# A change to a kernel

A Trainium2 kernel in raw Bass. Each change is traced through the code before it is run; then its result is given, and at the end why.

## The inputs

From the reference program:

~~~python
kernel_name = 'mk_flamingo_gated_d1_seqx_r4_fb8cf6'
~~~

The reference program's inputs, by name, type and shape:

~~~text
x: float32 [16, 256, 512]
ctx_2048: float32 [16, 256, 512]
g_xattn: float32 [1]
g_ffn: float32 [1]
L0_xattn_ssm_kernel: float32 [32, 512]
L0_xattn_D: float32 [32]
L0_ffn_conv_w: float32 [512, 2]
L0_ffn_Wq: float32 [512, 256]
L0_ffn_Wk: float32 [512, 256]
L0_ffn_Wv: float32 [512, 512]
L0_ffn_Wg: float32 [512, 512]
L0_ffn_router_w: float32 [16, 32, 2]
L0_ffn_Wout: float32 [512, 512]
~~~

## The kernel

This version passes the check below. Parts that the changes do not touch are left out, as marked.

~~~python
from contextlib import ExitStack
import numpy as np
import concourse.bass as bass
from concourse import mybir
ALU = mybir.AluOpType
ACT = mybir.ActivationFunctionType
F32 = mybir.dt.float32
F32R = mybir.dt.float32r
AX_X = mybir.AxisListType.X
AX_XY = mybir.AxisListType.XY
P = 128
EPS = 1e-5
C_ID, C_MASK, C_RANK, C_COS, C_SIN, C_COLS = 0, 128, 256, 384, 400, 416
C_ANTI, C_CENTRE, C_IND, C_END = 416, 544, 672, 676
def view(ap, dims):
    return bass.AP(tensor=ap.tensor, offset=ap.offset, ap=[ap.ap[0]] + dims)
def can_wait(value):
    return not isinstance(value, int) or value > 0
def flamingo_gated_layer(nc, x, ctx_t, g_xattn, g_ffn, ssm_kernel, ssm_D, conv_w, Wq, Wk, Wv_t, Wg,
                         router_w, Wout, consts, out):
    NB, ROWS, L = x.shape
    HD = NB // 2
    NH = ROWS // HD
    CH = L // P
    RH, HDV, RATIO = router_w.shape
    DK = Wq.shape[1]
    HDK = DK // RH
    DV = RH * HDV
# ... lines 29 to 31 left out
    HALF = HD // 2 * NB
# ... lines 33 to 36 left out
    G0 = V0 + DV
    PROJ = G0 + DV
# ... lines 39 to 41 left out
    with ExitStack() as stack:
# ... lines 43 to 50 left out
        const = sb("const", C_COLS)
        w_all_p = parts("w_all", CH, PROJ)
        w_out_p = parts("w_out", CH, L)
        w_conv = sb("w_conv", CH, 2)
        gates = sb("gates", 2)
        d_tap = sb("d_tap", 1)
        minus_half = sb("minus_half", RH)
# ... lines 58 to 72 left out
        toep = stack.enter_context(nc.sbuf_tensor("toep", [P, 2, 2, L], F32R))
        z_terms = sb("z_terms", CH, 8 * ROW)
        x2 = sb("x2", 4, L)
# ... lines 76 to 87 left out
        ratio = sb("ratio", RH)
        eps_w = sb("eps_w", RH)
        o_var = sb("o_var", RH)
        o_ve = sb("o_ve", RH)
        o_rstd = sb("o_rstd", RH)
        setup = ExitStack()
        taps = setup_sb("taps", P + L)
        taps_p = setup.enter_context(nc.sbuf_tensor("taps_p", [P, 2, P + L], F32R))
# ... lines 96 to 98 left out
        router_h = setup_sb("router_h", CH, P // HDV)
        wv_t = setup_sb("wv_t", CH, L)
        w_qk = setup_sb("w_qk", CH, 2 * DK)
        w_g = setup_sb("w_g", CH, DV)
        w_out = setup_sb("w_out", CH, L)
        setup.close()
        toep_raw = z_terms[:, CH - 1, 0:L]
        anti = z_terms[:, CH - 1, L:L + P]
        d_first = z_terms[:, CH - 1, L + P:L + P + 1]
        y_raw = sb("y_raw", CH, P)
        z_sum = y_raw
        yT_p = parts("yT", CH, P)
        qk_sb = sb("qk_sb", 2 * RH, HDK)
        rot_a = sb("rot_a", 2 * RH, HDK)
        rot_b = sb("rot_b", 2 * RH, HDK)
        v_sb = sb("v_sb", DV)
        gate_sb = sb("gate_sb", DV)
        qke = sb("qke", 2 * RH, HDK, RATIO)
        qeT = sb("qeT", CH, P)
        keT = sb("keT", CH, P)
        out_sb = sb("out_sb", 2, L)
        gated = sb("gated", DV)
        oT = sb("oT", CH, P)
        o_sq = sb("o_sq", RH, HDV)
        gatedT_p = parts("gatedT", CH, P)
        att = sb("att", CH, CH, P)
        bank = [stack.enter_context(nc.psum_tensor(f"bank{i}", [P, 512], F32)) for i in range(8)]
        ident = const[:, C_ID:C_ID + P]
        mask = const[:, C_MASK:C_MASK + P]
        rank = const[:, C_RANK:C_RANK + P]
# ... lines 129 to 133 left out
        s_stored = [sem(f"s_stored{i}") for i in range(2)]
# ... lines 135 to 144 left out
        gatedT_ps, zT_ps, out_ps, logit_ps, q_ps, v_ps, g_ps, cnt_ps = (
            sem(n) for n in ("gatedT_ps", "zT_ps", "out_ps", "logit_ps", "q_ps", "v_ps", "g_ps", "cnt_ps"))
        conv_ps = [sem(f"conv_ps{i}") for i in range(CH)]
        qeT_ps, keT_ps, qT_ps, xo_ps, oT_ps, o_ps = (
            sem(n) for n in ("qeT_ps", "keT_ps", "qT_ps", "xo_ps", "oT_ps", "o_ps"))
        attn_ps = [sem(f"attn_ps{i}") for i in range(CH)]
        gatedT_high, y_cur, y_ready, th_ready, qk_copied, v_copied, gate_ready = (
            sem(n) for n in ("gatedT_high", "y_cur", "y_ready", "th_ready", "qk_copied", "v_copied", "gate_ready"))
        qeT_sb, keT_sb, qx_ready, oT_sb, o_squared = (
            sem(n) for n in ("qeT_sb", "keT_sb", "qx_ready", "oT_sb", "o_squared"))
# ... lines 155 to 157 left out
        rot_prod, rot_ready, rstd1_ready, rstd2_ready, o_rstd_ready = (
            sem(n) for n in ("rot_prod", "rot_ready", "rstd1_ready", "rstd2_ready", "o_rstd_ready"))
        kv_ready = [sem(f"kv_ready{i}") for i in range(CH)]
        mul_done = [sem(f"mul_done{i}") for i in range(CH)]
        mask_done = [sem(f"mask_done{i}") for i in range(CH)]
        y_low, gatedT_ready = sem("y_low"), sem("gatedT_ready")
        sum_done = [sem(f"sum_done{i}") for i in range(CH)]
        (mul_last, y_conv, out_ready, ad_ready, u_ready, th1_ready, rth1_ready, ratio_ready, eps_ready,
         qke_ready, bn1_done, mv1_done, ve1_ready, nmr1_ready, qn_ready, x2_ready, bn2_done, mv2_done,
         ve2_ready, nmr2_ready, z_ready, o_summed, o_ve_ready, o_gated, gated_ready) = (
            sem(n) for n in ("mul_last", "y_conv", "out_ready", "ad_ready", "u_ready", "th1_ready", "rth1_ready",
                             "ratio_ready", "eps_ready", "qke_ready", "bn1_done", "mv1_done", "ve1_ready",
                             "nmr1_ready", "qn_ready", "x2_ready", "bn2_done", "mv2_done", "ve2_ready",
                             "nmr2_ready", "z_ready", "o_summed", "o_ve_ready", "o_gated", "gated_ready"))
        FIRST, LAST = -2, NH
        def run(eng, step):
            def peeled(h):
                step(h // 2, h % 2, h % 4, 0 <= h - 1, 0 <= h < NH, 0 <= h + 1 < NH, h + 2 < NH)
            for h in range(FIRST, LAST + 1):
                peeled(h)
        SCORE_BANKS = (2, 4, 5, 3)
        V_BANKS = (4, 5, 6, 3)
        PASSES = ((0, 0), (0, 1), (1, 0))
        block = stack.enter_context(nc.Block())
        @block.sync
        def _(eng):
# ... lines 184 to 186 left out
            eng.dma_start(toep_raw, bass.AP(tensor=first.tensor, offset=first.offset + 1, ap=[[1, P], [1, L]])
# ... lines 188 to 191 left out
            eng.dma_start(taps[0:NH, :], ssm_kernel).then_inc(s_taps_in, 16)
            eng.dma_start(d_tap[0:NH, :], ssm_D.rearrange("(h a) -> h a", a=1)).then_inc(s_taps_in, 16)
            eng.dma_start(kx[:, 1, :, :], ctx_t[1]).then_inc(s_kx[1], 16)
            eng.wait_ge(taps_ready, 2)
            eng.dma_start(taps_dram.ap(), taps_p[0:NH, :, :].bitcast(F32)).then_inc(s_taps_out, 16)
            eng.wait_ge(s_taps_out, 16)
            def toeplitz(p, h):
                src = taps_dram.ap()[h, 0, :]
                src = bass.AP(tensor=src.tensor, offset=src.offset + 1, ap=[[1, P], [P + L, 2], [1, L]])
                eng.dma_start(toep[:, p, :, :].bitcast(F32), src).then_inc(s_toep[p], 16)
            def step(t, p, q, tail, back, front, pre):
                h = 2 * t + p
                if pre:
# ... lines 205 to 207 left out
                    if can_wait(h + 1):
# ... lines 209 to 212 left out
                if not isinstance(h, int) or -1 <= h < NH - 3:
                    if can_wait(h + 2):
                        eng.wait_ge(kv_made[CH - 1], h + 2)
                    eng.dma_start(kx[:, 1 - p, :, :], ctx_t[h + 3]).then_inc(s_kx[1 - p], 16)
                if tail:
                    eng.wait_ge(out_ready, h)
                    eng.dma_start(og[h - 1], out_sb[:, 1 - p, :]).then_inc(s_stored[1 - p], 16)
            run(eng, step)
            for p in range(2):
                eng.wait_ge(s_stored[p], 16 * (NH // 2))
        @block.tensor
        def _(eng):
            def transpose4(dst, src, last):
                for c in range(CH):
                    ins = nc.tensor.transpose(dst[:, c * P:(c + 1) * P], src(c), ident)
                ins.then_inc(last, 1)
            def transpose_sums(h1):
                for c in range(CH):
                    eng.wait_ge(sum_done[c], h1 + 1)
                    ins = nc.tensor.transpose(bank[2][:, c * P:(c + 1) * P], z_sum[:, c, :], ident)
                ins.then_inc(xo_ps, 1)
            def conv(p, lc, h1):
                for mc in range(lc + 1):
                    if lc == mc:
                        eng.wait_ge(kv_ready[mc], h1 + 1)
                    for i, (a, b) in enumerate(PASSES):
                        ins = nc.tensor.matmul(bank[lc % 2][:, :], toep[:, 1 - p, a, (lc - mc) * P:(lc - mc + 1) * P],
                                               kv_p[b][:, 1 - p, mc, 0:FULL],
                                               start=(mc == 0 and i == 0), stop=(mc == lc and i == len(PASSES) - 1))
                        if mc == lc and i == len(PASSES) - 1:
                            ins.then_inc(conv_ps[lc], 1)
            def conv_last(p, h1):
                eng.wait_ge(kv_ready[CH - 1], h1 + 1)
                both = bank[2][:, :].rearrange("p (k n) -> p k n", k=2)
                for diag in range(CH):
                    taps_block = slice(diag * P, (diag + 1) * P)
# ... lines 249 to 251 left out
                    ins = nc.tensor.matmul(both[:, 0, diag * HALF:CH * HALF], toep[:, 1 - p, 1, taps_block],
                                           kv_pair[:, 0, 1 - p, 0:CH - diag, FULL:FULL + HALF],
                                           start=False, stop=(diag == CH - 1), skip_group_check=True)
                ins.then_inc(conv_last_ps, 1)
            def project(dst, src_p, w_p, c0, cols, done, low_ready, value, passes=range(len(PASSES))):
                for i in passes:
                    a, b = PASSES[i]
                    if a == 1:
                        eng.wait_ge(low_ready, value)
                    for c in range(CH):
                        ins = nc.tensor.matmul(dst[:, 0:cols], src_p[a][:, c, :], w_p[b][:, c, c0:c0 + cols],
                                               start=(i == 0 and c == 0), stop=(i == len(PASSES) - 1 and c == CH - 1))
                        if i == len(PASSES) - 1 and c == CH - 1:
                            ins.then_inc(done, 1)
            def prepare_logit_weights():
                eng.wait_ge(s_wv, 16)
                eng.wait_ge(router_step, 2)
                n = P // HDV
                for c in range(CH):
                    for d in range(CH):
                        ins = nc.tensor.matmul(bank[7][:, c * RH + d * n:c * RH + (d + 1) * n], wv_t[:, d, c * P:(c + 1) * P],
                                               router_h[:, d, :], start=True, stop=True)
                ins.then_inc(logit_w_ps, 1)
            def prepare_value_weights():
                for c in range(CH):
                    for d in range(CH):
                        ins = nc.tensor.matmul(bank[V_BANKS[c]][:, d * P:(d + 1) * P], wv_t[:, d, c * P:(c + 1) * P],
                                               prep[:, 0:P], start=True, stop=True)
                    ins.then_inc(v_w_ps, 1)
            eng.wait_ge(s_consts, 16)
            def step(t, p, q, tail, back, front, pre):
                h = 2 * t + p
                def attention_output():
# ... lines 285 to 287 left out
                    for c in range(CH):
                        for r in range(CH):
                            i = CH * c + r
                            ins = nc.tensor.matmul(bank[4][r * HDV:(r + 1) * HDV, c * P:(c + 1) * P],
                                                   v_sb[:, i * HDV:(i + 1) * HDV], att[:, r, c, :], start=True, stop=True)
                    ins.then_inc(oT_ps, 1)
# ... lines 294 to 300 stand in the diff
                    for c in range(CH):
                        for r in range(CH):
                            rows = slice(r * 32, r * 32 + 32)
                            ins = nc.tensor.matmul(bank[SCORE_BANKS[r]][:, c * P:(c + 1) * P], keT[rows, c, :],
# ... lines 305 to 310 stand in the diff
                        eng.wait_ge(keT_sb, h)
                    else:
                        eng.wait_ge(logit_low, 1)
                    transpose4(bank[7], lambda c: z[:, c * P:(c + 1) * P], zT_ps)
                if front:
# ... lines 316 to 321 left out
                    if can_wait(h + 1):
                        eng.wait_ge(mul_done[2], h + 1)
                    conv(p, 0, h + 1)
                    if can_wait(h + 1):
                        eng.wait_ge(mul_done[3], h + 1)
# ... lines 327 to 338 stand in the diff
                    elif can_wait(h + 1):
                        eng.wait_ge(x2_ready, h + 1)
                    conv_last(p, h + 1)
                if back:
# ... lines 343 to 346 left out
                    if can_wait(h):
                        eng.wait_ge(mask_done[3], h)
                    project(bank[3], yT_p, w_all_p, 0, DK, q_ps, y_low, h + 1, passes=(0, 1))
                    if can_wait(h - 1):
                        eng.wait_ge(out_ready, h - 1)
                    project(bank[6], yT_p, w_all_p, K0, DK + RH, logit_ps, y_low, h + 1, passes=(0, 1))
                    project(bank[3], yT_p, w_all_p, 0, DK, q_ps, y_low, h + 1, passes=(2,))
                    project(bank[6], yT_p, w_all_p, K0, DK + RH, logit_ps, y_low, h + 1, passes=(2,))
                if front:
                    eng.wait_ge(mul_done[1], h + 2)
                    conv(p, 3, h + 1)
                if back:
                    eng.wait_ge(u_ready, h + 1)
                    eng.wait_ge(qk_copied, h + 1)
                    nc.tensor.matmul(bank[6][:, 0:RH], rank, u[:, 0, :], start=True, stop=True).then_inc(cnt_ps, 1)
                if pre and h != -1:
                    eng.wait_ge(qn_ready, h + 3)
                    if front:
                        eng.wait_ge(mul_last, h + 2)
                    transpose4(bank[2], lambda c: qn[:, c * P:(c + 1) * P], qT_ps)
                if back:
# ... lines 368 to 383 stand in the diff
                        eng.wait_ge(g_low, 1)
                    project(bank[5], yT_p, w_all_p, G0, DV, g_ps, y_low, h + 1)
                if front:
                    if pre and h != -1:
                        eng.wait_ge(qx_ready, h + 3)
                    transpose_sums(h + 1)
                if h == -1:
# ... lines 391 to 412 stand in the diff
        def _(eng):
            eng.dma_start(const[:, :], consts[:, 0:C_COLS]).then_inc(s_consts, 16)
            eng.dma_start(prep[:, :], consts[:, C_CENTRE:C_END]).then_inc(s_prep, 16)
            eng.dma_start(router[:, :, :], router_w.rearrange("h v r -> (h v) r").rearrange("(c p) r -> p c r", p=P)
                          ).then_inc(s_prep, 16)
            def round_weights(c0, cols, src, loaded, n, done):
                eng.wait_ge(loaded, 16 * n)
                eng.activation(w_all_p[0][:, :, c0:c0 + cols], src[:, :, :], ACT.Copy).then_inc(done, 1)
            def round_logit_weights():
                eng.wait_ge(logit_w_ps, 1)
                eng.activation(w_all_p[0][:, :, LOG0:V0], bank[7][:, 0:CH * RH].rearrange("p (c n) -> p c n", c=CH), ACT.Copy
                               ).then_inc(logit_high, 1)
            def round_value_weights(c):
                eng.wait_ge(v_w_ps, c + 1)
                eng.activation(w_all_p[0][:, c, V0:G0], bank[V_BANKS[c]][:, :], ACT.Copy).then_inc(v_high, 1)
            def output_weights_high():
                eng.wait_ge(s_wout, 16)
                eng.activation(w_out_p[0][:, :, :], w_out[:, :, :], ACT.Copy).then_inc(wout_high, 1)
            def extend(dst, src, done):
                psum = src[:, :].rearrange("p (c n) -> p c n", c=CH)
                eng.activation(dst[:, :, 0:ROW], psum, ACT.Copy)
                eng.activation(dst[:, :, ROW:EXT], psum[:, :, 0:EXT - ROW], ACT.Copy).then_inc(done, 1)
            def kv_round(p, c, h2):
                eng.wait_ge(kv_made[c], h2 + 1)
                if can_wait(h2 - 1):
                    eng.wait_ge(conv_ps[CH - 1], h2 - 1)
                    eng.wait_ge(conv_last_ps, h2 - 1)
# ... lines 440 to 445 stand in the diff
                    if can_wait(h):
                        eng.wait_ge(y_low, h)
                    for c in range(CH):
                        ins = eng.activation(y_raw[:, c, :], bank[7][:, c * P:(c + 1) * P], ACT.Copy,
                                             scale=w_conv[:, c, 1:2])
                    ins.then_inc(y_cur, 1)
                if pre:
                    kv_round(p, 0, h + 2)
                if first_step:
                    eng.dma_start(wv_t[:, :, :], Wv_t.rearrange("(c p) n -> p c n", p=P)).then_inc(s_wv, 16)
                    eng.wait_ge(raw_d, 1)
                    eng.activation(toep[:, 0, 0, :], toep_raw, ACT.Copy).then_inc(toep_high, 1)
                if tail:
                    eng.wait_ge(oT_ps, h)
                    if can_wait(h - 1):
                        eng.wait_ge(o_ps, h - 1)
                    eng.activation(oT[:, :, :], bank[4][:, :].rearrange("p (c n) -> p c n", c=CH), ACT.Copy
# ... lines 463 to 465 left out
                if first_step:
                    eng.wait_ge(taps_d, 1)
                    eng.activation(taps_p[0:NH, 0, :], taps[0:NH, :], ACT.Copy).then_inc(taps_high, 1)
                    eng.dma_start(w_qk[:, :, 0:DK], Wq.rearrange("(c p) n -> p c n", p=P)).then_inc(s_wqk, 16)
                    eng.dma_start(w_qk[:, :, DK:2 * DK], Wk.rearrange("(c p) n -> p c n", p=P)).then_inc(s_wqk, 16)
                if back:
                    eng.wait_ge(y_conv, h + 1)
                    if can_wait(h):
                        eng.wait_ge(g_ps, h)
                    eng.activation(yT_p[0][:, :, :], y_raw[:, :, :], ACT.Silu).then_inc(y_high, 1)
                    eng.wait_ge(y_high, h + 1)
                    eng.activation(y_raw[:, :, :], y_raw[:, :, :], ACT.Silu).then_inc(y_ready, 1)
                if tail:
                    eng.wait_ge(o_ps, h)
                    if can_wait(h - 1):
                        eng.wait_ge(o_summed, h - 1)
                    eng.activation(o_sq[:, :, :], bank[4][:, :].rearrange("p (a n) -> p a n", n=HDV), ACT.Square
                                   ).then_inc(o_squared, 1)
                if front:
                    eng.wait_ge(conv_last_ps, h + 2)
                    if can_wait(h + 1):
                        eng.wait_ge(mul_last, h + 1)
                    eng.activation(y_last[:, :, :], bank[2][:, CH * HALF:2 * CH * HALF].rearrange("p (c n) -> p c n", c=CH),
                                   ACT.Copy).then_inc(last_copied, 1)
                if h == 0:
                    round_weights(G0, DV, w_g, s_wg, 1, g_high)
                if back:
                    eng.wait_ge(q_ps, h + 1)
                    if can_wait(h):
                        eng.wait_ge(rot_prod, 2 * h)
                    eng.activation(qk_sb[:, 0:RH, :], bank[3][:, 0:DK].rearrange("p (a n) -> p a n", n=HDK),
                                   ACT.Silu)
                    eng.wait_ge(logit_ps, h + 1)
                    eng.activation(qk_sb[:, RH:2 * RH, :], bank[6][:, 0:DK].rearrange("p (a n) -> p a n", n=HDK),
                                   ACT.Copy).then_inc(qk_copied, 1)
                    if can_wait(h):
                        eng.wait_ge(rth1_ready, h)
                    eng.activation(ad[:, :], bank[6][:, DK:DK + RH], ACT.Abs).then_inc(ad_ready, 1)
# ... lines 504 to 506 left out
                    eng.activation(th1[:, :], th[:, :], ACT.Copy, bias=1.0).then_inc(th1_ready, 1)
                if pre:
                    eng.wait_ge(rstd1_ready, h + 3)
                    eng.activation(nmr1[:, :], nmu1[:, :], ACT.Copy, scale=rstd1[:, 0:1]).then_inc(nmr1_ready, 1)
                    if can_wait(h + 2):
# ... lines 512 to 515 left out
                    if first_step:
                        eng.dma_start(gates[:, 0:1], g_xattn.rearrange("(a n) -> a n", a=1).partition_broadcast(P)
                                      ).then_inc(s_gates, 16)
                        eng.dma_start(gates[:, 1:2], g_ffn.rearrange("(a n) -> a n", a=1).partition_broadcast(P)
                                      ).then_inc(s_gates, 16)
                    if h == -1:
                        eng.wait_ge(s_gates, 48)
                        eng.activation(gates[:, :], gates[:, :], ACT.Tanh).then_inc(gates_ready, 1)
# ... lines 524 to 528 left out
                    if can_wait(h + 1):
                        eng.wait_ge(mul_last, h + 1)
                        eng.wait_ge(mul_done[CH - 1], h + 1)
# ... lines 532 to 535 left out
                        eng.dma_start(w_out[:, :, :], Wout.rearrange("(c p) n -> p c n", p=P)).then_inc(s_wout, 16)
                if back:
                    eng.wait_ge(v_ps, h + 1)
                    if can_wait(h):
                        eng.wait_ge(oT_ps, h)
# ... lines 541 to 557 stand in the diff
                    eng.wait_ge(qeT_ps, h + 1)
                    if can_wait(h):
                        for r in range(CH):
                            eng.wait_ge(attn_ps[r], h)
# ... lines 562 to 569 stand in the diff
                    eng.wait_ge(rstd2_ready, h + 2)
                    eng.activation(nmr2[:, :], nmu2[:, :], ACT.Copy, scale=rstd2[:, 0:1]).then_inc(nmr2_ready, 1)
                    if can_wait(h + 1):
                        eng.wait_ge(zT_ps, h + 1)
                    eng.wait_ge(nmr2_ready, h + 2)
                    eng.activation(z[:, :], x2[:, (q + 1) % 4, :], ACT.Identity, scale=rstd2[:, 0:1], bias=nmr2[:, 0:1]
# ... lines 576 to 581 left out
        def _(eng):
            eng.memset(minus_half[:, :], -0.5).then_inc(half_ready, 1)
            eng.wait_ge(half_ready, 1)
            def products(t, p, c, h2):
# ... lines 586 to 589 left out
                elif can_wait(h2):
                    eng.wait_ge(kv_ready[c + 2], h2)
                eng.tensor_tensor(view(kv[:, c % 2, 0:FULL], [[ROW, NROT], [1, ROW]]),
                                  view(kx[:, p, c, 0:ROW], [[0, NROT], [1, ROW]]),
                                  view(kx[:, p, c, 0:ROW], [[NB, NROT], [1, ROW]]), ALU.mult)
                eng.tensor_tensor(kv[:, c % 2, FULL:FULL + HALF], kx[:, p, c, 0:HALF],
                                  kx[:, p, c, HALF:2 * HALF], ALU.mult).then_inc(kv_made[c], 1)
            def kv_rest(p, c, h2):
                eng.wait_ge(kv_high[c], h2 + 1)
                eng.tensor_tensor(kv_p[1][:, p, c, :], kv[:, c % 2, :], kv_p[0][:, p, c, :].bitcast(F32), ALU.subtract
                                  ).then_inc(kv_ready[c], 1)
            def rsqrt(dst, src, n, ready, value, done):
                eng.wait_ge(ready, value)
                eng.tensor_tensor(dst[:, 0:n], src[:, 0:n], minus_half[:, 0:n], ALU.pow).then_inc(done, 1)
            def step(t, p, q, tail, back, front, pre):
# ... lines 605 to 607 left out
                if pre:
                    products(t, p, 0, h + 2)
                    products(t, p, 1, h + 2)
                if h == -2:
                    rsqrt(rstd1, ve1, 1, ve1_ready, h + 3, rstd1_ready)
# ... lines 613 to 623 stand in the diff
                    else:
                        eng.wait_ge(s_consts, 16)
                    eng.tensor_tensor(rot_a[:, :, :], qk_sb[:, :, :], view(const[:, C_COS:C_COS + 1], [[0, 2 * RH], [1, HDK]]),
                                      ALU.mult).then_inc(rot_prod, 1)
                    hf = HDK // 2
                    sin = const[:, C_SIN:C_SIN + 1]
                    eng.tensor_tensor(view(rot_b[:, 0, 0:1], [[HDK, 2 * RH], [hf, 2], [1, hf]]),
                                      view(qk_sb[:, 0, hf:hf + 1], [[HDK, 2 * RH], [-hf, 2], [1, hf]]),
                                      view(sin, [[0, 2 * RH], [hf, 2], [1, hf]]), ALU.mult).then_inc(rot_prod, 1)
                    eng.wait_ge(rot_prod, 2 * h + 2)
                    if can_wait(h):
                        eng.wait_ge(keT_ps, h)
                        eng.wait_ge(qeT_ps, h)
                    eng.tensor_tensor(qke[:, :, :, 0], rot_a[:, :, :], rot_b[:, :, :], ALU.add).then_inc(rot_ready, 1)
# ... lines 638 to 648 left out
        def _(eng):
            def split_taps_high():
                eng.wait_ge(s_taps_in, 32)
                eng.tensor_tensor(taps[0:NH, P:P + 1], taps[0:NH, P:P + 1], d_tap[0:NH, :], ALU.add).then_inc(taps_d, 1)
                eng.memset(u[:, :, :], 0.0).then_inc(taps_ready, 1)
            def split_taps_low():
                eng.wait_ge(taps_high, 1)
                eng.tensor_tensor(taps_p[0:NH, 1, :], taps[0:NH, :], taps_p[0:NH, 0, :].bitcast(F32), ALU.subtract
                                  ).then_inc(taps_ready, 1)
            def first_toeplitz():
                eng.wait_ge(s_raw, 48)
                eng.scalar_tensor_tensor(out=toep_raw[:, 0:P], in0=anti, scalar=d_first, in1=toep_raw[:, 0:P],
                                         op0=ALU.mult, op1=ALU.add).then_inc(raw_d, 1)
            def first_toeplitz_low():
                eng.wait_ge(raw_d, 1)
                eng.wait_ge(toep_high, 1)
                eng.tensor_tensor(toep[:, 0, 1, :], toep_raw, toep[:, 0, 0, :].bitcast(F32), ALU.subtract).then_inc(toep_first, 1)
            def first_rest(c):
                eng.wait_ge(kv_high[c], 1)
                eng.tensor_tensor(kv_p[1][:, 0, c, :], kv[:, c % 2, :], kv_p[0][:, 0, c, :].bitcast(F32), ALU.subtract
                                  ).then_inc(kv_ready[c], 1)
            def router_columns():
                eng.wait_ge(s_prep, 32)
                eng.tensor_tensor(router_d[:, :], router[:, :, 1], router[:, :, 0], ALU.subtract).then_inc(router_step, 1)
                eng.wait_ge(router_step, 1)
                n = P // HDV
                eng.tensor_tensor(router_h[:, :, :], view(prep[:, P:P + 1], [[0, CH], [1, n]]),
                                  view(router_d[:, 0:1], [[1, CH], [0, n]]), ALU.mult).then_inc(router_step, 1)
            def weights_low(c0, cols, src, high, done):
                eng.wait_ge(high, 1)
                eng.tensor_tensor(w_all_p[1][:, :, c0:c0 + cols], src[:, :, :],
                                  w_all_p[0][:, :, c0:c0 + cols].bitcast(F32), ALU.subtract).then_inc(done, 1)
            def logit_weights_low():
                eng.wait_ge(logit_high, 1)
                eng.tensor_tensor(w_all_p[1][:, :, LOG0:V0], bank[7][:, 0:CH * RH].rearrange("p (c n) -> p c n", c=CH),
                                  w_all_p[0][:, :, LOG0:V0].bitcast(F32), ALU.subtract).then_inc(logit_low, 1)
            def value_weights_low(c):
                eng.wait_ge(v_high, c + 1)
                eng.tensor_tensor(w_all_p[1][:, c, V0:G0], bank[V_BANKS[c]][:, :], w_all_p[0][:, c, V0:G0].bitcast(F32),
                                  ALU.subtract).then_inc(v_low, 1)
            def output_weights_low():
                eng.wait_ge(wout_high, 1)
                eng.tensor_tensor(w_out_p[1][:, :, :], w_out[:, :, :], w_out_p[0][:, :, :].bitcast(F32), ALU.subtract
                                  ).then_inc(wout_low, 1)
            def multiply(p, lc, h1):
                eng.wait_ge(conv_ps[lc], h1 + 1)
                if lc == 0:
                    eng.wait_ge(qx_ready, h1 + 1)
                    if can_wait(h1):
# ... lines 698 to 700 left out
                eng.tensor_tensor(view(z_terms[:, lc, 0:1], [[2 * ROW, NROT], [2, ROW]]),
                                  view(y[:, 0:1], [[ROW, NROT], [1, ROW]]),
                                  view(q, [[NB, NROT], [1, ROW]]), ALU.mult)
                first = 2 * NB + 1
                eng.tensor_tensor(view(z_terms[:, lc, first:first + 1], [[2 * (ROW + NB), NROT - 1], [2, ROW]]),
                                  view(y[:, ROW:ROW + 1], [[ROW, NROT - 1], [1, ROW]]),
                                  view(q, [[0, NROT - 1], [1, ROW]]), ALU.mult).then_inc(mul_done[lc], 1)
            def sum_terms(c, h1):
                eng.wait_ge(mul_last, h1 + 1)
                eng.wait_ge(mul_done[c], h1 + 1)
                if can_wait(h1):
                    eng.wait_ge(xo_ps, h1)
                eng.tensor_reduce(z_sum[:, c, :], view(z_terms[:, c, 0:1], [[2, ROW], [2 * ROW, NROT], [1, 2]]), AX_XY, ALU.add
                                  ).then_inc(sum_done[c], 1)
# ... lines 715 to 720 stand in the diff
                                         ).then_inc(qke_ready, 1)
            def multiply_last(p, h1):
                eng.wait_ge(conv_last_ps, h1 + 1)
                both = bank[2][:, :].rearrange("p (k c n) -> p k c n", k=2, c=CH)
                eng.wait_ge(last_copied, h1 + 1)
                eng.tensor_tensor(y_last[:, :, :], both[:, 0, :, :], y_last[:, :, :], ALU.add).then_inc(last_added, 1)
                eng.wait_ge(last_added, h1 + 1)
                y = view(y_last[:, 0, 0:1], [[HALF, CH], [NB, 4], [1, NB]])
                q = qx[:, 1 - p, 0, :]
                a, b = 1, 2 * (3 * ROW + HALF) + 1
                eng.tensor_tensor(view(z_terms[:, 0, a:a + 1], [[8 * ROW, CH], [2 * (ROW + NB), 4], [2, NB]]), y,
                                  view(q[:, HALF:HALF + 1], [[EXT, CH], [NB, 4], [1, NB]]), ALU.mult)
                eng.tensor_tensor(view(z_terms[:, 0, b:b + 1], [[8 * ROW, CH], [2 * NB, 4], [2, NB]]), y,
                                  view(q[:, 0:1], [[EXT, CH], [NB, 4], [1, NB]]), ALU.mult).then_inc(mul_last, 1)
            def norm_x(t, p, h):
# ... lines 736 to 741 left out
                if can_wait(h + 2):
                    eng.wait_ge(qn_ready, h + 2)
                eng.tensor_scalar(nmu1[:, :], mv1[:, 0:1], -1.0, None, ALU.mult)
                eng.tensor_scalar(ve1[:, :], mv1[:, 1:2], EPS, None, ALU.add).then_inc(ve1_ready, 1)
            def step(t, p, q, tail, back, front, pre):
                h = 2 * t + p
                setup_step = isinstance(h, int) and h == -1
# ... lines 749 to 755 left out
                if back:
                    eng.wait_ge(y_cur, h + 1)
                    for c in range(CH):
                        cur = y_raw[:, c, :].rearrange("p (j l) -> p j l", l=NB)[:, :, 1:NB]
                        prev = bank[7][:, c * P:(c + 1) * P].rearrange("p (j l) -> p j l", l=NB)[:, :, 0:NB - 1]
                        ins = eng.scalar_tensor_tensor(out=cur, in0=prev, scalar=w_conv[:, c, 0:1], in1=cur,
                                                       op0=ALU.mult, op1=ALU.add)
                    ins.then_inc(y_conv, 1)
# ... lines 764 to 767 left out
                if back:
                    eng.wait_ge(y_high, h + 1)
                    eng.wait_ge(y_ready, h + 1)
                    eng.tensor_tensor(yT_p[1][:, :, :], y_raw[:, :, :], yT_p[0][:, :, :].bitcast(F32), ALU.subtract
                                      ).then_inc(y_low, 1)
                if tail:
                    eng.wait_ge(o_squared, h)
                    eng.tensor_reduce(o_var[:, :], o_sq[:, :, :], AX_X, ALU.add).then_inc(o_summed, 1)
                    eng.wait_ge(o_summed, h)
                    eng.wait_ge(eps_ready, h)
                    eng.scalar_tensor_tensor(out=o_ve[:, :], in0=o_var[:, :], scalar=1.0 / HDV, in1=eps_w[:, :],
                                             op0=ALU.mult, op1=ALU.add).then_inc(o_ve_ready, 1)
                    eng.wait_ge(gate_ready, h)
# ... lines 781 to 786 stand in the diff
                    first_toeplitz()
                    split_taps_high()
                    first_toeplitz_low()
                    split_taps_low()
# ... lines 791 to 794 left out
                if back:
                    eng.wait_ge(ad_ready, h + 1)
                    if can_wait(h):
                        eng.wait_ge(cnt_ps, h)
                        eng.wait_ge(qke_ready, h)
# ... lines 800 to 811 stand in the diff
                if back:
                    eng.wait_ge(th1_ready, h + 1)
                    eng.reciprocal(rth1[:, :], th1[:, :]).then_inc(rth1_ready, 1)
                if front:
# ... lines 816 to 821 left out
                if back:
                    eng.wait_ge(rot_ready, h + 1)
                    if can_wait(h):
                        eng.wait_ge(keT_ps, h)
                        eng.wait_ge(qeT_ps, h)
                    eng.wait_ge(u_ready, h + 1)
                    signed_copy()
                if back:
# ... lines 830 to 839 stand in the diff
                    eng.wait_ge(xo_ps, h + 2)
                    if h == -1:
                        eng.wait_ge(gates_ready, 1)
                    eng.scalar_tensor_tensor(out=x2[:, (q + 1) % 4, :], in0=bank[2][:, :], scalar=gates[:, 0:1],
                                             in1=x_in[:, 1 - p, :], op0=ALU.mult, op1=ALU.add).then_inc(x2_ready, 1)
                    eng.wait_ge(x2_ready, h + 2)
                    eng.bn_stats(stats2[:, :], x2[:, (q + 1) % 4, :]).then_inc(bn2_done, 1)
# ... lines 847 to 850 left out
                    if can_wait(h + 1):
                        eng.wait_ge(z_ready, h + 1)
                    eng.tensor_scalar(nmu2[:, :], mv2[:, 0:1], -1.0, None, ALU.mult)
                    eng.tensor_scalar(ve2[:, :], mv2[:, 1:2], EPS, None, ALU.add).then_inc(ve2_ready, 1)
                if back:
                    eng.wait_ge(ratio_ready, h + 1)
                    eng.scalar_tensor_tensor(out=eps_w[:, :], in0=ratio[:, :], scalar=4 * EPS, in1=ratio[:, :],
                                             op0=ALU.mult, op1=ALU.mult).then_inc(eps_ready, 1)
                if setup_step:
                    weights_low(0, 2 * DK, w_qk, qk_high, qk_low)
                    for c in range(CH):
                        value_weights_low(c)
# ... lines 863 to 880 stand in the diff
    pos = p % NB
    same = (p[:, None] // NB == p[None, :] // NB) & (pos[:, None] <= pos[None, :])
    inv = (np.float32(1.0) / np.float32(10000.0) ** (np.arange(0, HDK, 2, dtype=np.float32) / np.float32(HDK)))
    f = pos[:, None].astype(np.float32) * inv[None, :].astype(np.float32)
    cos, sin = np.cos(f), np.sin(f)
    rank = same + np.diag(pos + 1.0)
    heads = p[:, None] // HDV == np.arange(P // HDV)[None, :]
    centre = np.eye(P) - heads @ heads.T / HDV
    parts = [np.eye(P), same * HDK ** -0.5 / 2, rank, cos, cos, -sin, sin, np.eye(P)[:, ::-1], centre, heads]
# ... lines 890 to 892 left out
def context_columns(ctx, HD, NH):
    NB, ROWS, L = ctx.shape
    a = ctx.reshape(NB, NH, HD, L // P, P)[..., ::-1].transpose(1, 4, 3, 2, 0)
    a = np.concatenate([a, a[:, :, :, :HD // 2]], axis=3)
    return np.ascontiguousarray(a.reshape(NH, P, L // P, (HD + HD // 2) * NB))
# ... lines 898 to 921 left out
~~~

## The check

Each version is built for the chip and then run in the instruction-level simulator with its race detector on. The run must end, and the outputs must be finite and agree with the reference within bounds. A version can fail by a data race, a semaphore race, a deadlock, NaN or inf, wrong values, a read of memory that it has not written, or a refusal by the build. The simulator fills memory that was never written with NaN and refuses most reads of bytes that still belong to an earlier tile. The race detector takes semaphore waits and drains, with what follows from them, as order. Queue order serves between TensorE's matmuls and transposes, except in the row-tile case below; on another engine it does not order a compute instruction's write after an earlier compute instruction's read, whatever the distance. It also counts as data races, when nothing orders them, two engines on one PSUM bank and 32-partition quadrant, reads included; two matmuls from different row tiles of one tiling mode into one bank and quadrant; and two Pool instructions in which different Q7 cores both read or both write the same 16 partitions, the cores being counted from each operand's start partition. A wait on an engine's compute instruction covers its earlier compute instructions. Most reads of SBUF or PSUM bytes last written under another tensor's name are refused, padding included.

## Change 1, to the kernel above

~~~diff
--- before.py
+++ after.py
@@ -294,7 +294,8 @@
                 def scores():
                     eng.wait_ge(qeT_sb, h + 1)
                     eng.wait_ge(keT_sb, h + 1)
-                    eng.wait_ge(gate_ready, h + 1)
+                    if h != LAST - 1:
+                        eng.wait_ge(gate_ready, h + 1)
                     if front:
                         eng.wait_ge(x2_ready, h + 2)
                     eng.wait_ge(v_copied, h + 1)
@@ -305,6 +306,43 @@
                                                    qeT[rows, c, :], start=True, stop=True)
                             if c == CH - 1:
                                 ins.then_inc(attn_ps[r], 1)
+                def output(h, passes):
+                    eng.wait_ge(gatedT_high, h)
+                    if h < NH:
+                        eng.wait_ge(ratio_ready, h + 1)
+                    project(bank[6], gatedT_p, w_out_p, 0, L, out_ps, gatedT_ready, h, passes=passes)
+                def turn_gated(h):
+                    eng.wait_ge(gated_ready, h)
+                    if h < NH:
+                        eng.wait_ge(y_conv, h + 1)
+                    transpose4(bank[7], lambda c: gated[:, c * P:(c + 1) * P], gatedT_ps)
+                def closing_attention():
+                    eng.wait_ge(qke_ready, h + 1)
+                    transpose4(bank[3], lambda c: qke[:, 4 * c:4 * c + 4, :, :], qeT_ps)
+                    eng.wait_ge(mul_done[CH - 1], h + 1)
+                    transpose4(bank[1], lambda c: qke[:, RH + 4 * c:RH + 4 * c + 4, :, :], keT_ps)
+                    project(bank[0], yT_p, w_all_p, G0, DV, g_ps, y_low, h + 1, passes=(0,))
+                    scores()
+                    project(bank[0], yT_p, w_all_p, G0, DV, g_ps, y_low, h + 1, passes=(1, 2))
+                def closing_output(h):
+                    for half in range(2):
+                        eng.wait_ge(gated_ready, h + half)
+                        if half == 0:
+                            eng.wait_ge(gatedT_ready, h - 1)
+                        for c in (2 * half, 2 * half + 1):
+                            ins = nc.tensor.transpose(bank[(7, 3)[half]][:, c * P:(c + 1) * P], gated[:, c * P:(c + 1) * P], ident)
+                        ins.then_inc(gatedT_ps, 1)
+                    for half in range(2):
+                        eng.wait_ge(gatedT_high, h + half)
+                        if half == 0:
+                            eng.wait_ge(out_ready, h - 1)
+                        for a, b in PASSES:
+                            if a == 1:
+                                eng.wait_ge(gatedT_ready, h + half)
+                            for c in (2 * half, 2 * half + 1):
+                                ins = nc.tensor.matmul(bank[6][:, 0:L], gatedT_p[a][:, c, :], w_out_p[b][:, c, 0:L],
+                                                       start=(c == 0 and a == 0 and b == 0), stop=(c == CH - 1 and a == 1))
+                    ins.then_inc(out_ps, 1)
                 if back:
                     eng.wait_ge(z_ready, h + 1)
                     if can_wait(h):
@@ -327,12 +365,17 @@
                     conv(p, 1, h + 1)
                 if tail:
                     attention_output()
+                if h == LAST:
+                    output(h - 1, (0,))
                 if front:
                     eng.wait_ge(mul_done[0], h + 2)
                     conv(p, 2, h + 1)
                 if tail:
                     eng.wait_ge(oT_sb, h)
                     transpose4(bank[4], lambda c: oT[:, c, :], o_ps)
+                if h == LAST:
+                    output(h - 1, (1, 2))
+                    closing_output(h)
                 if front:
                     if can_wait(h):
                         eng.wait_ge(mask_done[0], h)
@@ -368,16 +411,14 @@
                     if can_wait(h):
                         eng.wait_ge(o_gated, h)
                     project(bank[4], yT_p, w_all_p, V0, DV, v_ps, y_low, h + 1)
-                if tail:
-                    eng.wait_ge(gated_ready, h)
-                    if back:
-                        eng.wait_ge(y_conv, h + 1)
-                    else:
-                        eng.wait_ge(keT_sb, h)
-                    transpose4(bank[7], lambda c: gated[:, c * P:(c + 1) * P], gatedT_ps)
+                if tail and back and h != LAST - 1:
+                    turn_gated(h)
                 if h == -1:
                     prepare_logit_weights()
-                if back:
+                if h == LAST - 1:
+                    closing_attention()
+                    turn_gated(h)
+                elif back:
                     if can_wait(h):
                         eng.wait_ge(mask_done[2], h)
                     if h == 0:
@@ -391,22 +432,17 @@
                     eng.wait_ge(qn_ready, h + 3)
                     transpose4(bank[0], lambda c: qn[:, c * P:(c + 1) * P], qT_ps)
                     prepare_value_weights()
-                if back:
+                if back and h != LAST - 1:
                     eng.wait_ge(qke_ready, h + 1)
                     transpose4(bank[3], lambda c: qke[:, 4 * c:4 * c + 4, :, :], qeT_ps)
                     if tail:
                         eng.wait_ge(gatedT_ready, h)
                     transpose4(bank[7], lambda c: qke[:, RH + 4 * c:RH + 4 * c + 4, :, :], keT_ps)
-                if tail:
+                if tail and back and h != LAST - 1:
                     if h == 1:
                         eng.wait_ge(wout_low, 1)
-                    eng.wait_ge(gatedT_high, h)
-                    if back:
-                        eng.wait_ge(ratio_ready, h + 1)
-                    else:
-                        eng.wait_ge(out_ready, h - 1)
-                    project(bank[6], gatedT_p, w_out_p, 0, L, out_ps, gatedT_ready, h)
-                if back:
+                    output(h, range(len(PASSES)))
+                if back and h != LAST - 1:
                     scores()
             run(eng, step)
         @block.scalar
@@ -440,6 +476,17 @@
                 eng.activation(kv_p[0][:, p, c, :], kv[:, c % 2, :], ACT.Copy).then_inc(kv_high[c], 1)
             def step(t, p, q, tail, back, front, pre):
                 h = 2 * t + p
+                def gated_high(h, c0, c1, b=7):
+                    eng.wait_ge(gatedT_ps, h + c0 // 2)
+                    if c0 == 0 and can_wait(h - 1):
+                        eng.wait_ge(out_ps, h - 1)
+                    eng.activation(gatedT_p[0][:, c0:c1, :], bank[b][:, c0 * P:c1 * P].rearrange("p (c n) -> p c n", n=P),
+                                   ACT.Copy).then_inc(gatedT_high, 1)
+                def open_gate(b):
+                    eng.wait_ge(g_ps, h + 1)
+                    if can_wait(h):
+                        eng.wait_ge(gated_ready, h)
+                    eng.activation(gate_sb[:, :], bank[b][:, :], ACT.Silu).then_inc(gate_ready, 1)
                 first_step = isinstance(h, int) and h == -2
                 if back:
                     eng.wait_ge(zT_ps, h + 1)
@@ -541,17 +588,10 @@
                     eng.activation(v_sb[:, :], bank[4][:, :], ACT.Copy).then_inc(v_copied, 1)
                 if h == 0:
                     output_weights_high()
-                if tail:
-                    eng.wait_ge(gatedT_ps, h)
-                    if can_wait(h - 1):
-                        eng.wait_ge(out_ps, h - 1)
-                    eng.activation(gatedT_p[0][:, :, :], bank[7][:, :].rearrange("p (c n) -> p c n", c=CH), ACT.Copy
-                                   ).then_inc(gatedT_high, 1)
-                if back:
-                    eng.wait_ge(g_ps, h + 1)
-                    if can_wait(h):
-                        eng.wait_ge(gated_ready, h)
-                    eng.activation(gate_sb[:, :], bank[5][:, :], ACT.Silu).then_inc(gate_ready, 1)
+                if tail and back and h != LAST - 1:
+                    gated_high(h, 0, CH)
+                if back and h != LAST - 1:
+                    open_gate(5)
                 if pre and h != -1:
                     kv_round(p, 2, h + 2)
                 if back:
@@ -562,8 +602,15 @@
                     eng.activation(qeT[:, :, :], bank[3][:, :].rearrange("p (c n) -> p c n", c=CH), ACT.Copy
                                    ).then_inc(qeT_sb, 1)
                     eng.wait_ge(keT_ps, h + 1)
-                    eng.activation(keT[:, :, :], bank[7][:, :].rearrange("p (c n) -> p c n", c=CH), ACT.Copy
+                    keT_bank = bank[1] if h == LAST - 1 else bank[7]
+                    eng.activation(keT[:, :, :], keT_bank[:, :].rearrange("p (c n) -> p c n", c=CH), ACT.Copy
                                    ).then_inc(keT_sb, 1)
+                if h == LAST - 1:
+                    open_gate(0)
+                    gated_high(h, 0, CH)
+                if h == LAST:
+                    gated_high(h, 0, 2)
+                    gated_high(h, 2, CH, 3)
                 if pre and h != -1:
                     kv_round(p, 3, h + 2)
                 if front:
@@ -613,11 +660,18 @@
                 if pre:
                     kv_rest(p, 0, h + 2)
                     kv_rest(p, 1, h + 2)
-                if tail:
+                if h == LAST - 1:
+                    eng.wait_ge(rot_ready, h + 1)
+                if h == LAST:
+                    eng.wait_ge(o_ve_ready, h)
+                    for half in range(2):
+                        cols = slice(half * RH // 2, (half + 1) * RH // 2)
+                        eng.tensor_tensor(o_rstd[:, cols], o_ve[:, cols], minus_half[:, cols], ALU.pow).then_inc(o_rstd_ready, 1)
+                elif tail:
                     rsqrt(o_rstd, o_ve, RH, o_ve_ready, h, o_rstd_ready)
                 if pre and h >= 0:
                     rsqrt(rstd1, ve1, 1, ve1_ready, h + 3, rstd1_ready)
-                if back:
+                if back and h != LAST - 1:
                     eng.wait_ge(qk_copied, h + 1)
                     if can_wait(h):
                         eng.wait_ge(rot_ready, h)
@@ -715,6 +769,37 @@
             def mask_scores(r):
                 eng.tensor_tensor(att[:, r, :, :], bank[SCORE_BANKS[r]][:, :].rearrange("p (c n) -> p c n", c=CH),
                                   view(mask[:, 0:1], [[0, CH], [1, P]]), ALU.mult).then_inc(mask_done[r], 1)
+            def closing_rotation(h):
+                eng.wait_ge(qk_copied, h + 1)
+                eng.wait_ge(rot_ready, h)
+                eng.tensor_tensor(rot_a[:, :, :], qk_sb[:, :, :], view(const[:, C_COS:C_COS + 1], [[0, 2 * RH], [1, HDK]]),
+                                  ALU.mult).then_inc(rot_prod, 1)
+                hf = HDK // 2
+                eng.tensor_tensor(view(rot_b[:, 0, 0:1], [[HDK, 2 * RH], [hf, 2], [1, hf]]),
+                                  view(qk_sb[:, 0, hf:hf + 1], [[HDK, 2 * RH], [-hf, 2], [1, hf]]),
+                                  view(const[:, C_SIN:C_SIN + 1], [[0, 2 * RH], [hf, 2], [1, hf]]), ALU.mult
+                                  ).then_inc(rot_prod, 1)
+                eng.wait_ge(rot_prod, 2 * h + 2)
+                eng.wait_ge(keT_ps, h)
+                eng.wait_ge(qeT_ps, h)
+                eng.tensor_tensor(qke[:, :, :, 0], rot_a[:, :, :], rot_b[:, :, :], ALU.add).then_inc(rot_ready, 1)
+            def apply_rstd(h, a0, a1):
+                eng.wait_ge(o_rstd_ready, h + 2 * a0 // RH)
+                eng.wait_ge(o_gated, h)
+                heads = gated[:, a0 * HDV:a1 * HDV].rearrange("p (a n) -> p a n", n=HDV)
+                eng.tensor_tensor(heads, heads, view(o_rstd[:, a0:a0 + 1], [[1, a1 - a0], [0, HDV]]), ALU.mult
+                                  ).then_inc(gated_ready, 1)
+            def gated_low(h, c0, c1, b=7):
+                eng.wait_ge(gatedT_high, h + c0 // 2)
+                eng.tensor_tensor(gatedT_p[1][:, c0:c1, :], bank[b][:, c0 * P:c1 * P].rearrange("p (c n) -> p c n", n=P),
+                                  gatedT_p[0][:, c0:c1, :].bitcast(F32), ALU.subtract).then_inc(gatedT_ready, 1)
+            def add_output(h):
+                t, p, q = h // 2, h % 2, h % 4
+                eng.wait_ge(out_ps, h)
+                if h >= 3:
+                    eng.wait_ge(s_stored[1 - p], 16 * (t + p - 1))
+                eng.scalar_tensor_tensor(out=out_sb[:, 1 - p, :], in0=bank[6][:, :], scalar=gates[:, 1:2],
+                                         in1=x2[:, (q - 1) % 4, :], op0=ALU.mult, op1=ALU.add).then_inc(out_ready, 1)
             def signed_copy():
                 eng.scalar_tensor_tensor(out=qke[:, :, :, 1], in0=qke[:, :, :, 0], scalar=2.0,
                                          in1=view(u[:, 0, 0:1], [[1, 2 * RH], [0, HDK]]), op0=ALU.mult, op1=ALU.mult
@@ -781,6 +866,8 @@
                     if can_wait(h - 1):
                         eng.wait_ge(gatedT_ps, h - 1)
                     eng.tensor_tensor(gated[:, :], bank[4][:, :], gate_sb[:, :], ALU.mult).then_inc(o_gated, 1)
+                if h == LAST - 1:
+                    closing_rotation(h)
                 if pre and h != -1:
                     norm_x(t, p, h)
                 if h == -2:
@@ -800,12 +887,8 @@
                     eng.tensor_scalar(u[:, :, :], view(bank[6][:, DK:DK + 1], [[0, 2], [1, RH]]), 0.0, 0.5, ALU.is_gt, ALU.subtract).then_inc(u_ready, 1)
                 if h == 0:
                     weights_low(G0, DV, w_g, g_high, g_low)
-                if tail:
-                    eng.wait_ge(o_rstd_ready, h)
-                    eng.wait_ge(o_gated, h)
-                    eng.tensor_tensor(gated[:, :].rearrange("p (a n) -> p a n", n=HDV),
-                                      gated[:, :].rearrange("p (a n) -> p a n", n=HDV),
-                                      view(o_rstd[:, 0:1], [[1, RH], [0, HDV]]), ALU.mult).then_inc(gated_ready, 1)
+                if tail and back and h != LAST - 1:
+                    apply_rstd(h, 0, RH)
                 if front:
                     sum_terms(0, h + 1)
                     sum_terms(1, h + 1)
@@ -830,10 +913,10 @@
                     eng.wait_ge(cnt_ps, h + 1)
                     eng.wait_ge(rth1_ready, h + 1)
                     eng.tensor_tensor(ratio[:, :], rth1[:, :], bank[6][:, 0:RH], ALU.mult).then_inc(ratio_ready, 1)
-                if tail:
-                    eng.wait_ge(gatedT_high, h)
-                    eng.tensor_tensor(gatedT_p[1][:, :, :], bank[7][:, :].rearrange("p (c n) -> p c n", c=CH),
-                                      gatedT_p[0][:, :, :].bitcast(F32), ALU.subtract).then_inc(gatedT_ready, 1)
+                if h == LAST - 1:
+                    apply_rstd(h, 0, RH)
+                elif tail and back:
+                    gated_low(h, 0, CH)
                 if setup_step:
                     logit_weights_low()
                 if front:
@@ -863,18 +946,23 @@
                 if h == 0:
                     output_weights_low()
                     eng.wait_ge(wout_low, 1)
-                if tail:
-                    eng.wait_ge(out_ps, h)
-                    if not isinstance(h, int) or h >= 3:
-                        eng.wait_ge(s_stored[1 - p], 16 * (t + p - 1))
-                    eng.scalar_tensor_tensor(out=out_sb[:, 1 - p, :], in0=bank[6][:, :], scalar=gates[:, 1:2],
-                                             in1=x2[:, (q - 1) % 4, :], op0=ALU.mult, op1=ALU.add).then_inc(out_ready, 1)
+                if tail and back and h != LAST - 1:
+                    add_output(h)
                 if back:
                     for r in range(CH):
                         eng.wait_ge(attn_ps[r], h + 1)
                         if r == 0 and can_wait(h):
                             eng.wait_ge(oT_ps, h)
                         mask_scores(r)
+                if h == LAST - 1:
+                    gated_low(h, 0, CH)
+                if h == LAST:
+                    add_output(h - 1)
+                    for half in range(2):
+                        apply_rstd(h, half * RH // 2, (half + 1) * RH // 2)
+                    for half in range(2):
+                        gated_low(h, 2 * half, 2 * half + 2, (7, 3)[half])
+                    add_output(h)
             run(eng, step)
 def shape_constants(NB, HDK, HDV):
     p = np.arange(P)
~~~

### Trace

**Step 1. Hunks in order.**
- PE `scores`: the `gate_ready` wait is dropped at h = NH-1.
- PE helpers: `output` (bank 6), `turn_gated` (bank 7), `closing_attention` (banks 3, 1, 0), `closing_output` (banks 7, 3, 6).
- PE at LAST: `output(h-1,(0,))`, then `(1,2)`, then `closing_output(h)`.
- PE blocks for turning gated, G projection, qke transposes, output and scores are rerouted at NH-1.
- ACT: `gated_high` and `open_gate` helpers; keT comes from bank 1 at NH-1; gate comes from bank 0; LAST is done in halves.
- Pool: at NH-1 no rotation, only a `rot_ready` wait; at LAST two half `pow`s.
- DVE helpers: `closing_rotation`, `apply_rstd`, `gated_low`, `add_output`, moved at NH-1 and LAST.

Let H = NH-1 (tail and back only). LAST = NH (tail only). Earlier steps keep their old instructions and order.

**Step 2. Semaphore totals.** `gated_ready`, `gatedT_ps`, `gatedT_high` and `gatedT_ready` equal h after step h up to H. At LAST two halves each take them to NH and NH+1. `gated_high(h, c0, ..)` waits `h + c0 // 2`: NH, NH+1. `apply_rstd` waits `h + 2 * a0 // RH`: NH for a0=0, NH+1 for a0=RH/2, matching Pool's two `o_rstd_ready`. `out_ps` and `out_ready` stay at H-1 through step H, then become H and NH. `closing_output` increments `out_ps` once, after both halves. Sync waits `out_ready` H, then NH; both are reached.

**Step 3. Does Pool plus DVE on `rot_ready`/`rot_prod` make an ambiguous wait?** Pool leaves `rot_ready`=H and `rot_prod`=2H. DVE waits `rot_ready, h` first, then increments `rot_prod` twice and waits 2H+2. ACT's `rot_prod, 2 * h` wait precedes `qk_copied`, which DVE also waits on. Only Pool's increments can meet that wait, so each threshold has one source.

**Step 4. Rotation buffers on DVE.** `rot_a`/`rot_b` were read by Pool's add, closed by `rot_ready` ≥ H. `qke[...,0]` was read by DVE's `signed_copy` and by PE at H-1; `keT_ps` and `qeT_ps` ≥ H cover PE, and PE had waited for `qke_ready`. The read of `rot_a`/`rot_b` waits `rot_prod`; `signed_copy` waits `rot_ready, h + 1`. `const` is ordered through Pool's `s_consts` wait. All operands are SBUF fp32 from partition 0, legal on VectorE. The swapped-half view covers hf..2hf-1 then 0..hf-1, as Pool's did.

**Step 5. Step H for a cycle.** PE's q projection needs `mask_done[3]` of H-1. Logits need `out_ready` H-1, reached in step H-1. ACT gives `qk_copied`; DVE's rotation comes after its `o_gated`, so PE's `o_gated` wait before the V projection is not held by it. DVE then does u, rth1, `signed_copy` (`qke_ready`=NH) and ratio. Ratio needs `cnt_ps`, issued by PE before `closing_attention`. `apply_rstd(H)` needs Pool, which needs only `rot_ready` NH and `o_ve_ready` H, both already issued by DVE. PE transposes q and k, G pass 0, then scores, which need `v_copied`, `qeT_sb`, `keT_sb`; ACT issues all three before `open_gate(0)`. PE finishes G, so `g_ps`=NH; `turn_gated(H)` needs `gated_ready` H, issued by DVE before its masks. ACT `gated_high(H)` then releases DVE `gated_low(H)`, which follows the masks. No cycle appears.

**Step 6. Bank 1 and bank 0 at H.** Bank 1 last held conv lc=3, read by `multiply`. `eng.wait_ge(mul_done[CH - 1], h + 1)` is NH, the count for head H. Bank 0 held lc=2, whose reader has no wait of its own here. The preceding `qke_ready` ≥ NH is a step-H DVE instruction, and a wait covers earlier ones, so all of DVE's step H-1 is included. The bank 0 group starts in pass 0 and continues in passes 1 and 2; scores write banks 2, 4, 5, 3. The Trainium skill's PSUM page says clearing is confined to the bank and quadrants written, so the partial sum survives.

**Step 7. The dropped `mask_done[2]` and `gate_ready` waits for bank 5.** Readers were `mask_scores(2)` of H-1 and the gate Silu of H-1. The mask is covered by the printed `mask_done[3], h` wait, a later DVE instruction. The Silu was waited for in `scores` at H-1. The Silu of H reads bank 0. Bank 2's readers lie before the same DVE wait; banks 3 and 4 have `qeT_sb` and `v_copied`. Each row tile still has its own bank.

**Step 8. Bank 7 at H.** z is read by ACT (`y_cur`) and then DVE (`y_conv`); `turn_gated` waits `y_conv, h + 1`. keT no longer goes there. DVE `gated_low` waits for ACT's `gatedT_high`, so those reads do not overlap. At LAST the first half waits `gatedT_ready, h - 1` = H, the last DVE read.

**Step 9. Bank 3 at LAST.** Last reader is `mask_scores(3)` of H. PE waits `gated_ready` ≥ NH, a DVE instruction after that mask. The second half writes columns 256..511 of bank 3; ACT reads `bank[3][:, 2P:4P]` and DVE does likewise with b=3.

**Step 10. Bank 6.** `output(H)` waits `ratio_ready` NH before overwriting the counts; u's and ad's reads precede the cnt matmul through `u_ready`. `closing_output` waits `out_ready, h - 1` = H, given by `add_output(H)`. DVE issues that before the halves; it waits `out_ps` H, which PE gives first, and `s_stored` for an earlier store. Start is true only at c=0, a=b=0; stop and the increment fall on c=3, a=1. All four chunks times three passes are accumulated: 12 matmuls.

**Step 11. SBUF reuse.** `gated` is rewritten at LAST after `gatedT_ps` ≥ H. `gate_sb` at H is rewritten after `gated_ready` ≥ H, past DVE's read. `gatedT_p[0]` waits `out_ps` H at LAST; `gatedT_p[1]` inherits it through `gatedT_high`. Is `eps_w` rewritten too early, now that `apply_rstd` moved? Its reader made `o_ve`; DVE waits `o_rstd_ready` H in `apply_rstd` before the `eps_w` block, closing it. Pool rewrites `o_rstd` after `o_ve_ready` ≥ NH, which follows `apply_rstd(H)`. `o_ve` at LAST follows that `o_rstd_ready` wait. Half ranges: PE transposes columns 0..255 while DVE scales 256..511, disjoint, given RH·HDV = 512.

**Step 12. Output addressing.** `add_output(h-1)` recomputes t, p, q from its own h, so slot and `x2[(q-1)%4]` match sync's store. `s_stored` thresholds equal the old formula. x2 is not rewritten after H-1.

**Step 13. Hidden lines.** `attention_output`'s waits are left out and its block is unchanged; its v and mask inputs still come from the same semaphores. Setup paths at h=-1, 0 and 1 retain `g_low` and `wout_low`.

**Step 14. Weighing.** No open fault remains. The riskiest new access is the g projection into bank 0 after the conv read, closed by `eng.wait_ge(qke_ready, h + 1)` and the `mul_done[CH - 1]` wait. Next is the write into bank 3 at LAST, closed by `gated_ready`. The forecast is a pass, with residual doubt in the omitted lines.

Verdict before the run: it passes the check (chance of passing: 86 in 100).

### Result

The version passed the check. It also gave the right result on a Trainium2 chip.

## Why change 1 passed

A near version failed with a data race:

~~~text
PsumBankConflict: PSUM bank conflict (core 0): PE WRITE(bank7) and the earlier Activation READ(bank7) both use PSUM bank 7, partitions 0-31, and nothing orders them: the earlier instruction is Activation instruction #950 and engine PE is only synchronized with Activation instructions through #949.
Prior Instruction I-9554 : ACT Activation wait:S[out_ps]>=31 out=[dt.float32r@gatedT_high_set:[[512, 128], [1, 256]]] in=[dt.float32@bank7_set:[[512, 128], [1, 256]], 0, 1, 0] func=ActivationFunctionType.Copy  update:S[gatedT_high]++1
[cut]
~~~

From that version to this one:

~~~diff
--- before.py
+++ after.py
@@ -331,5 +331,5 @@
                             eng.wait_ge(gatedT_ready, h - 1)
                         for c in (2 * half, 2 * half + 1):
-                            ins = nc.tensor.transpose(bank[7][:, c * P:(c + 1) * P], gated[:, c * P:(c + 1) * P], ident)
+                            ins = nc.tensor.transpose(bank[(7, 3)[half]][:, c * P:(c + 1) * P], gated[:, c * P:(c + 1) * P], ident)
                         ins.then_inc(gatedT_ps, 1)
                     for half in range(2):
@@ -477,9 +477,9 @@
             def step(t, p, q, tail, back, front, pre):
                 h = 2 * t + p
-                def gated_high(h, c0, c1):
+                def gated_high(h, c0, c1, b=7):
                     eng.wait_ge(gatedT_ps, h + c0 // 2)
                     if c0 == 0 and can_wait(h - 1):
                         eng.wait_ge(out_ps, h - 1)
-                    eng.activation(gatedT_p[0][:, c0:c1, :], bank[7][:, c0 * P:c1 * P].rearrange("p (c n) -> p c n", n=P),
+                    eng.activation(gatedT_p[0][:, c0:c1, :], bank[b][:, c0 * P:c1 * P].rearrange("p (c n) -> p c n", n=P),
                                    ACT.Copy).then_inc(gatedT_high, 1)
                 def open_gate(b):
@@ -611,5 +611,5 @@
                 if h == LAST:
                     gated_high(h, 0, 2)
-                    gated_high(h, 2, CH)
+                    gated_high(h, 2, CH, 3)
                 if pre and h != -1:
                     kv_round(p, 3, h + 2)
@@ -790,7 +790,7 @@
                 eng.tensor_tensor(heads, heads, view(o_rstd[:, a0:a0 + 1], [[1, a1 - a0], [0, HDV]]), ALU.mult
                                   ).then_inc(gated_ready, 1)
-            def gated_low(h, c0, c1):
+            def gated_low(h, c0, c1, b=7):
                 eng.wait_ge(gatedT_high, h + c0 // 2)
-                eng.tensor_tensor(gatedT_p[1][:, c0:c1, :], bank[7][:, c0 * P:c1 * P].rearrange("p (c n) -> p c n", n=P),
+                eng.tensor_tensor(gatedT_p[1][:, c0:c1, :], bank[b][:, c0 * P:c1 * P].rearrange("p (c n) -> p c n", n=P),
                                   gatedT_p[0][:, c0:c1, :].bitcast(F32), ALU.subtract).then_inc(gatedT_ready, 1)
             def add_output(h):
@@ -962,5 +962,5 @@
                         apply_rstd(h, half * RH // 2, (half + 1) * RH // 2)
                     for half in range(2):
-                        gated_low(h, 2 * half, 2 * half + 2)
+                        gated_low(h, 2 * half, 2 * half + 2, (7, 3)[half])
                     add_output(h)
             run(eng, step)
~~~

The place most open to failure is the pair of half transposes in `closing_output`. The second half waits only for `eng.wait_ge(gated_ready, h + half)`, which DVE gives. Nothing makes PE wait for ACT's or DVE's read of the first half.

In the near version both halves used bank 7. The message names ACT #950, which waits `out_ps` >= 31 and reads 256 columns. That is `gated_high(h, 0, 2)` at `LAST`, with `out_ps` waited to `h - 1`, so h is 32. PE was synchronized with ACT only through #949. The PE write's own row is cut, but it is the second half's transposes: ACT #950 waits for the first half's, and PE writes bank 7 nowhere else after them. The columns are disjoint, but the rule goes by bank and 32-partition quadrant, reads included. It stands in the check's terms, the message and the Trainium skill's PSUM page.

`bank[(7, 3)[half]]` moves that write to bank 3. `gated_high(h, 2, CH, 3)` and `(7, 3)[half]` in the DVE call read it there. While ACT reads bank 3, DVE may read bank 7, which is allowed. DVE reads bank 3 only after ACT's second `gatedT_high`.

Bank 3's earlier reader, `mask_scores(3)` of h = 31, precedes the `apply_rstd` whose `gated_ready` PE waits for.

The trace in hindsight. Step 9 comes nearest: it closes bank 3's last reader and matches the columns of both readers. It does not say why the second half needs a bank of its own, namely that PE's second transposes are unordered with ACT's and DVE's reads of bank 7. Step 14 ranks bank 0 as the riskiest access instead. Recounted and right: `gated_ready` NH and NH+1, `out_ps` H at the closing wait, 12 matmuls, `mul_done` NH. Step 11's 512-column width follows from printed lines: `DV = RH * HDV`, and the product of the 512-column `bank[4][:, :]` into `gated[:, :]`. Step 13 rests on left-out lines, the waits of `attention_output`. The pass settles those as far as the simulator sees; the chip run adds a right result.

To carry over. When a PSUM evacuation is split so that the producer's second part can run beside a reader of the first, check bank and quadrant, not columns: either the producer waits for the reader or the parts use different banks or quadrants, and the last reader of the new bank and quadrant must be ordered too.
